# A change to a kernel

A Trainium2 kernel in raw Bass. Each change is traced through the code before it is run; then its result is given, and at the end why.

## The inputs

From the reference program:

~~~python
kernel_name = 'mk_vit_tower_cls_d1_tok_img768_r4_d9675c'
~~~

The reference program's inputs, by name, type and shape:

~~~text
x: float32 [128, 3, 64, 64]
cls_tok: float32 [1, 1, 192]
L0_tok_proj_weight: float32 [192, 3, 32, 32]
L0_tok_proj_bias: float32 [192]
L0_tok_pinv: float32 [256, 1024]
L0_attn_w_qkv: float32 [192, 576]
L0_attn_b_qkv: float32 [576]
L0_attn_w_out: float32 [192, 192]
L0_attn_b_out: float32 [192]
L0_ffn_in_weight: float32 [768, 192]
L0_ffn_in_bias: float32 [768]
L0_ffn_out_weight: float32 [768, 192]
~~~

## The kernel

This version passes the check below. Parts that the changes do not touch are left out, as marked.

~~~python
from contextlib import ExitStack
import concourse.bass as bass
from concourse import mybir
F32 = mybir.dt.float32
F32R = mybir.dt.float32r
ALU = mybir.AluOpType
ACT = mybir.ActivationFunctionType
AX = mybir.AxisListType
P = 128
E = 192
EH = E // 2
HEADS, DK = 12, 16
HH = HEADS // 2
B, C, PIX = 128, 3, 256
OLD = 1024
NP, NT = 16, 17
GB = 16
G = B // GB
GT = GB * NP
TILES = GT // P
CW = 2 * GB
QT = GB * NT
QW = QT + 32 - NT
SB = 8
STEPS = GB // SB
HK = HH * NT
HID = 768
HC = HID // P
XC = C * PIX // P
OC = OLD // P
EPS = 1e-5
SCALE = DK ** -0.5
WARM = 2
def vit_tower(nc, xt, wt, pinvt, pbias, cls, wqkv, bqkv, bv, wout, bout, win, bin_, w2, ident, hmask, v_dram, vcls_dram,
              out_p, out_c):
    with ExitStack() as ctx:
        def sb(name, shape, dt=F32):
            return ctx.enter_context(nc.sbuf_tensor(name, shape, dt))
        def pb(name):
            return ctx.enter_context(nc.psum_tensor(name, [P, 512], F32))
        def sem(name):
            return ctx.enter_context(nc.semaphore(name))
# ... lines 43 to 64 left out
        hb_s = sb("hb_s", [P, 4, TILES, E])
# ... lines 66 to 71 left out
        xn2 = sb("xn2", [P, TILES + 1, E])
        xs1 = sb("xs1", [P, TILES, 2, E], F32R)
        xs2 = sb("xs2", [P, TILES + 1, 2, E], F32R)
        xT1 = sb("xT1", [P, 3, GT + CW], F32R)
        xT2 = sb("xT2", [P, 3, GT + P], F32R)
# ... lines 77 to 89 left out
        cT = sb("cT", [EH, 2, 2, GT])
        cTc = sb("cTc", [EH, 2, B])
        h2 = sb("h2", [P, 2, TILES, E])
# ... lines 93 to 97 left out
        d_ps = [pb("d0"), pb("d1"), pb("d2"), pb("d3")]
        s_ps, a_ps = pb("s_ps"), pb("a_ps")
        v_ps = [pb("v0"), pb("v1")]
        fold_ps = [s_ps, a_ps, v_ps[0], v_ps[1]]
        def qkv_bank(p, f):
            return d_ps[(2, 3, 0 if p else 1)[f]]
        def half_bank(p, f, m):
            bank = (s_ps, a_ps)[f] if p == 0 and m == 1 else qkv_bank(p, f)
            return bank[:, 0:GT + CW] if p == 0 else bank[:, m * GT:(m + 1) * GT]
        def attn_bank(s):
            return v_ps[0] if s == 1 else a_ps
        def turn_bank(p, t):
            return d_ps[t + (2 if p else 0)]
        def ffn_bank(g, f):
            return d_ps[(3, 2 if g == G - 2 else 0, 1)[f]]
        w_in = [sem(f"w_in{k}") for k in range(OC)]
        x_in = [sem("x_in0"), sem("x_in1")]
        cls_in, small_in, wqkv_in, late_in, win_in = map(sem, ("cls_in", "small_in", "wqkv_in", "late_in", "win_in"))
        v_in = [sem("v_in0"), sem("v_in1")]
        v_stored, vcls_stored, vcls_in = map(sem, ("v_stored", "vcls_stored", "vcls_in"))
        out_done = [sem("out_done0"), sem("out_done1"), sem("out_done2")]
        pe_fold, pe_embed, pe_t1, pe_qk, pe_v, pe_s, pe_pt, pe_pv, pe_ct, pe_o, pe_t2, pe_f1, pe_f2 = map(sem, (
            "pe_fold", "pe_embed", "pe_t1", "pe_qk", "pe_v", "pe_s", "pe_pt", "pe_pv", "pe_ct", "pe_o", "pe_t2",
            "pe_f1", "pe_f2"))
        pe_cls_t = sem("pe_cls_t")
        act_x1, act_qk, act_exp, act_pt, act_ct, act_x2, act_g, act_hi1, act_hi2, act_w = map(sem, (
            "act_x1", "act_qk", "act_exp", "act_pt", "act_ct", "act_x2", "act_g", "act_hi1", "act_hi2", "act_w"))
        act_cls_x, act_cls_hi = map(sem, ("act_cls_x", "act_cls_hi"))
        dve_fold, dve_h, dve_xn, dve_lo, dve_k, dve_val, dve_sub, dve_cx, dve_h2, dve_xn2, dve_lo2, dve_out = map(sem, (
            "dve_fold", "dve_h", "dve_xn", "dve_lo", "dve_k", "dve_val", "dve_sub", "dve_cx", "dve_h2", "dve_xn2",
            "dve_lo2", "dve_out"))
        dve_ve, dve_chain, dve_cls_xn, dve_cls_lo, dve_cls_val, dve_init, dve_w = map(sem, (
            "dve_ve", "dve_chain", "dve_cls_xn", "dve_cls_lo", "dve_cls_val", "dve_init", "dve_w"))
        pool_rstd, pool_hb, pool_zero, pool_w = map(sem, ("pool_rstd", "pool_hb", "pool_zero", "pool_w"))
        ITER = range(-2, G + 1)
# ... lines 133 to 143 left out
        def _(sp):
            def load_x(g):
                if g >= 2:
                    sp.wait_ge(pe_embed, TILES * (g - 1))
                sp.dma_start(x_s[:, g % 2], xt[g]).then_inc(x_in[g % 2], 16)
# ... lines 149 to 162 left out
            def place_v(g):
                sp.wait_ge(dve_val, g + 1)
                sp.dma_start(v_dram[g].rearrange("(t p) e -> p t e", p=P), v_tok[:]).then_inc(v_stored, 16)
                if g >= 2:
                    sp.wait_ge(pe_pv, STEPS * (g - 1))
                sp.wait_ge(v_stored, 16 * (g + 1))
                for h in range(HH):
# ... lines 170 to 195 left out
        def _(pe):
            def mm(out, lhsT, rhs, start, stop):
                return pe.matmul(out, lhsT, rhs, start=start, stop=stop)
            def split_product(out, hi, lo, cols, xT, n):
                mm(out, hi[:, 0, cols], xT[:, 0, 0:n], True, False)
                mm(out, lo[:, 0, cols], xT[:, 0, 0:n], False, False)
                mm(out, lo[0:E - P, 1, cols], xT[0:E - P, 1, 0:n], False, False)
                mm(out, hi[:, 1, cols], xT[:, 1, 0:n], False, False)
                return mm(out, hi[:, 2, cols], xT[:, 2, 0:n], False, True)
            def fold(k):
                pe.wait_ge(w_in[k], 32 if k % 2 == 0 else 16)
                for ph in range(2):
                    for n in range(2):
                        last = mm(fold_ps[2 * ph + n][:, 0:288], pinv_s[:, k, ph * P:(ph + 1) * P],
                                  wt_s[:, k, n * 288:(n + 1) * 288], k == 0, k == OC - 1)
                        if k == OC - 1:
                            last.then_inc(pe_fold, 1)
            def embed(g, t, bank):
                if t == 0:
                    pe.wait_ge(x_in[g % 2], 16 * (g // 2 + 1))
                for c in range(XC):
                    last = mm(bank[:, 0:E], x_s[:, g % 2, c, t * P:(t + 1) * P], wf[:, c % 2, c // 2, :],
                              c == 0, c == XC - 1)
                last.then_inc(pe_embed, 1)
            def turn(bank, xs, t):
                src = xs[:, t].rearrange("p a e -> p (a e)")
                for c in range(3):
                    last = pe.transpose(bank[:, c * P:(c + 1) * P].bitcast(F32R), src[:, c * P:(c + 1) * P], id_r[:, :])
                return last
            def project_v(bank, t, at):
                cols, tok = slice(2 * E, 3 * E), slice(t * P, (t + 1) * P if t < TILES else GT + CW)
                out = bank[0:tok.stop - tok.start, at:at + E]
                x0, x1, x2 = (xT1[:, c, tok] for c in range(3))
                mm(out, x0, wqkv_hi[:, 0, cols], True, False)
                mm(out, x0, wqkv_lo[:, 0, cols], False, False)
                mm(out, xT1[0:E - P, 1, tok], wqkv_lo[0:E - P, 1, cols], False, False)
                mm(out, x1, wqkv_hi[:, 1, cols], False, False)
                return mm(out, x2, wqkv_hi[:, 2, cols], False, True)
            def project(g, f):
                n = GT + (CW if g == 0 else 0)
                for m in range(2):
                    last = split_product(half_bank(g, f, m)[0:EH, :], wqkv_hi, wqkv_lo,
                                         slice(f * E + m * EH, f * E + (m + 1) * EH), xT1, n)
                return last
            def scores(s):
                g = s // STEPS
                pe.wait_ge(dve_k, g + 1)
                pe.wait_ge(act_qk, 2 * g + 2)
                if s >= 1:
                    pe.wait_ge(dve_sub, s)
                for tl in range(2):
                    for j in range(4):
                        b = (s % STEPS) * SB + tl * 4 + j
                        for hf in range(2):
                            last = mm(s_ps[32 * j:32 * j + 32, tl * 204 + hf * HK:tl * 204 + (hf + 1) * HK],
                                      qT[:, g % 2, hf, b * NT:b * NT + 32], kbd[:, g % 2, hf, b, :], True, True)
                last.then_inc(pe_s, 1)
            def p_transposes(s):
                pe.wait_ge(act_exp, s + 1)
                if s >= 2:
                    pe.wait_ge(act_ct, s)
                for tl in range(2):
                    for hf in range(2):
                        last = pe.transpose(attn_bank(s)[0:HK, (tl * 2 + hf) * P:(tl * 2 + hf + 1) * P],
                                            pexp[:, tl, hf * HK:(hf + 1) * HK], id_s[:, :])
                last.then_inc(pe_pt, 1)
            def pv(s):
                g = s // STEPS
                pe.wait_ge(act_pt, s + 1)
                if s % STEPS == 0:
                    pe.wait_ge(v_in[g % 2], 16 * 2 * HH * (g // 2 + 1))
                if s == 0:
                    pe.wait_ge(vcls_in, 16 * HH)
                for tl in range(2):
                    for hf in range(2):
                        for j in range(4):
                            last = mm(attn_bank(s)[32 * j:32 * j + 32, tl * E + hf * EH:tl * E + (hf + 1) * EH],
                                      pT[:, s % 2, tl, hf, 32 * j:32 * j + 32],
                                      vbd[:, g % 2, (s % STEPS) * SB + tl * 4 + j, hf, :], True, True)
                last.then_inc(pe_pv, 1)
            def c_transposes(s):
                pe.wait_ge(dve_cx, s + 1)
                for tl in range(2):
                    for hf in range(2):
                        last = pe.transpose(attn_bank(s)[0:EH, (hf * 2 + tl) * P:(hf * 2 + tl + 1) * P],
                                            cx[:, tl, hf * EH:(hf + 1) * EH], id_s[:, :])
                last.then_inc(pe_ct, 1)
            def out_proj(bank, lhs, t):
                for kc in range(2):
                    last = mm(bank[:, 0:E], lhs[:, kc, t * P:(t + 1) * P], wout_s[:, kc, :], kc == 0, kc == 1)
                last.then_inc(pe_o, 1)
            def ffn1(bank, f):
                for m in range(2):
                    last = split_product(bank[:, m * GT:(m + 1) * GT], win_hi, win_lo,
                                         slice((2 * f + m) * P, (2 * f + m + 1) * P), xT2, GT)
                last.then_inc(pe_f1, 1)
            def ffn2(bank, t):
                for c in range(HC):
                    last = mm(bank[:, 0:E], gl[:, c, t * P:(t + 1) * P], w2_s[:, c, :], c == 0, c == HC - 1)
                last.then_inc(pe_f2, 1)
# ... lines 296 to 300 left out
            pe.wait_ge(dve_cls_lo, 1)
            turn(d_ps[0], xs1, 0).then_inc(pe_cls_t, 1)
            fold(4)
            fold(5)
            pe.wait_ge(act_cls_x, 1)
            pe.wait_ge(dve_w, 1)
            project_v(d_ps[2], TILES, 0).then_inc(pe_v, 1)
            fold(6)
            fold(7)
            pe.wait_ge(dve_fold, 4)
            def project_group(p, f):
                pe.wait_ge(act_x1, p + 1)
                if f < 2 and p == 0:
                    pe.wait_ge(dve_h, 2 * TILES)
                if f < 2:
                    project(p, f).then_inc(pe_qk, 1)
                else:
                    for t in range(TILES):
                        last = project_v(qkv_bank(p, f), t, t * E)
                    last.then_inc(pe_v, 1)
            def embed_group(a, t):
                if t == 0 and a >= 3:
                    pe.wait_ge(dve_h2, TILES * (a - 2))
                if a == 0:
                    pe.wait_ge(dve_cls_val, 1)
                if a == 2 and t == 1:
                    pe.wait_ge(dve_val, 1)
                embed(a, t, d_ps[t + (2 if a == 1 else 0)])
            def turn_group(p):
                pe.wait_ge(dve_lo, p + 1)
                if p == 0:
                    pe.wait_ge(dve_h, TILES)
                if p >= 3:
                    pe.wait_ge(dve_out, TILES * (p - 2))
                turn(turn_bank(p, 0), xs1, 0)
                turn(turn_bank(p, 1), xs1, 1).then_inc(pe_t1, 1)
            def second_ffn(e, t):
                if t == 0:
                    pe.wait_ge(act_g, 3 * e + 3)
                ffn2(d_ps[2 + t], t)
            for a in range(2):
                for t in range(TILES):
                    embed_group(a, t)
            turn_group(0)
            for f in (2, 1, 0):
                project_group(0, f)
            for i in range(G):
                prj, emb, fin = i + 1 < G, i + 2 < G, i >= 1
                p, a, d = i + 1, i + 2, i - 1
                s0, s1 = STEPS * i, STEPS * i + 1
                if i == 0:
                    embed_group(a, 0)
                scores(s0)
                if i == 0:
                    embed_group(a, 1)
                if i >= 2:
                    second_ffn(i - 2, 0)
                    if i < G - 1:
                        second_ffn(i - 2, 1)
                if fin:
                    if d == 0:
                        pe.wait_ge(late_in, 16 * 3)
                    pe.wait_ge(act_ct, STEPS * (d + 1))
                    pe.wait_ge(act_g, 3 * d)
                    out_proj(d_ps[0], cT[:, d % 2], 0)
                    out_proj(d_ps[1], cT[:, d % 2], 1)
                if prj:
                    turn_group(p)
                p_transposes(s0)
                if i == G - 1:
                    second_ffn(i - 2, 1)
                if emb and i >= 1:
                    embed_group(a, 0)
                if i == 0:
                    project_group(p, 1)
                    scores(s1)
                    pe.wait_ge(dve_h, TILES * a + 1)
                    project_group(p, 2)
                    p_transposes(s1)
                    project_group(p, 0)
                if i == G - 2:
                    project_group(p, 1)
                pv(s0)
                if i >= 1:
                    scores(s1)
                if emb and i >= 1:
                    embed_group(a, 1)
                if fin:
                    pe.wait_ge(dve_lo2, d + 1)
                    turn(v_ps[0], xs2, 0)
                    turn(v_ps[1], xs2, 1).then_inc(pe_t2, 1)
                c_transposes(s0)
                if emb and i >= 1:
                    project_group(p, 1)
                    pe.wait_ge(dve_h, TILES * a + 1)
                if prj and i >= 1:
                    project_group(p, 2)
                if i >= 1:
                    p_transposes(s1)
                if prj and i >= 1:
                    project_group(p, 0)
                if i == G - 1:
                    pe.wait_ge(act_ct, s0 + 1)
                    out_proj(d_ps[0], cT[:, i % 2], 0)
                    pe.wait_ge(dve_out, TILES * d)
                if fin and not emb:
                    pe.wait_ge(act_x2, d + 1)
                    if prj:
                        pe.wait_ge(act_qk, 2 * p + 1)
                    ffn1(d_ps[3], 0)
                pv(s1)
                if fin and emb:
                    pe.wait_ge(act_x2, d + 1)
                    if d == 0:
                        pe.wait_ge(pool_w, 1)
                    pe.wait_ge(act_qk, 2 * p + 1)
                    ffn1(d_ps[3], 0)
                if fin:
                    if prj:
                        pe.wait_ge(dve_val, p + 1)
                    if not emb:
                        ffn1(ffn_bank(d, 1), 1)
                c_transposes(s1)
                if fin:
                    if emb:
                        ffn1(ffn_bank(d, 1), 1)
                        pe.wait_ge(dve_h, TILES * a + 2)
                    ffn1(d_ps[1], 2)
                if i == G - 1:
                    pe.wait_ge(dve_lo2, G)
                    turn(d_ps[0], xs2, 2).then_inc(pe_t2, 1)
            def early_ffn(bank, chunks):
                for n, c in enumerate(chunks):
                    last = split_product(bank[:, n * P:(n + 1) * P], win_hi, win_lo, slice(c * P, (c + 1) * P),
                                         xT2[:, :, GT:GT + P], P)
                last.then_inc(pe_f1, 1)
            pe.wait_ge(act_ct, STEPS * G)
            out_proj(s_ps, cT[:, (G - 1) % 2], 1)
            out_proj(a_ps, cTc, 0)
            second_ffn(G - 2, 0)
            pe.wait_ge(act_x2, G)
            early_ffn(v_ps[0], range(4))
            early_ffn(v_ps[1], range(4, HC))
            pe.wait_ge(dve_lo2, G + 1)
            turn(d_ps[0], xs2, 0)
            turn(s_ps, xs2, 1).then_inc(pe_t2, 1)
            second_ffn(G - 2, 1)
            pe.wait_ge(act_g, 3 * (G - 1) + 2)
            ffn2(d_ps[1], 2)
            pe.wait_ge(act_x2, G + 1)
            pe.wait_ge(dve_out, TILES * (G - 1))
            for f in range(3):
                ffn1((d_ps[2], d_ps[3], a_ps)[f], f)
            for f in range(3):
                pe.wait_ge(act_g, 3 * (G - 1) + 2 + f + 1)
                for c in (2 * f, 2 * f + 1):
                    for t in range(2):
# ... lines 458 to 461 left out
        def _(act):
            act.dma_start(hcls[:], cls.partition_broadcast(P)).then_inc(cls_in, 16)
            act.dma_start(wqkv_raw[:], wqkv).then_inc(wqkv_in, 16)
            for dst, src in ((id_s[:], ident), (mask_s[:], hmask), (bqkv_s[:], bqkv),
                             (pbias_s[:], pbias.partition_broadcast(P)), (bout_s[:], bout.partition_broadcast(P)),
                             (bv_s[:], bv.partition_broadcast(P))):
                act.dma_start(dst, src).then_inc(small_in, 16)
            def exp(s):
                act.wait_ge(dve_sub, s + 1)
                if s >= 1:
                    act.wait_ge(pe_pt, s)
                act.activation(pexp[:], ssub[:], ACT.Exp, scale=SCALE).then_inc(act_exp, 1)
            def p_out(s):
                act.wait_ge(pe_pt, s + 1)
                act.activation(pT[:, s % 2].rearrange("p a b q -> p (a b q)"), attn_bank(s)[0:HK, :], ACT.Copy).then_inc(act_pt, 1)
            def c_out(s):
                g = s // STEPS
                act.wait_ge(pe_ct, s + 1)
                if s % STEPS == 0 and g >= 2:
                    act.wait_ge(pe_o, TILES * (g - 1))
                src = attn_bank(s)[0:EH, :].rearrange("p (h b q) -> p h b q", h=2, q=32)
                dst = cT[:, g % 2, :, (s % STEPS) * P:(s % STEPS + 1) * P].rearrange("p h (b q) -> p h b q", q=NP)
                act.activation(dst, src[:, :, :, 0:NP], ACT.Copy)
                act.activation(cTc[:, :, s * SB:(s + 1) * SB], src[:, :, :, NP], ACT.Copy).then_inc(act_ct, 1)
            def with_bias(f, m, src, dst):
                return act.activation(dst, src, ACT.Identity, bias=bqkv_s[:, 2 * f + m:2 * f + m + 1])
            def images(f, r, m):
                return (qT[:, r, m, 0:QT], kT[:, m, :])[f].rearrange("p (b t) -> p b t", t=NT)
            def qk_out(g, f):
                act.wait_ge(pe_qk, 2 * g + (1 if f == 1 else 2))
                if f == 0 and g >= 2:
                    act.wait_ge(pe_s, STEPS * (g - 1))
                if f == 1 and g >= 1:
                    act.wait_ge(dve_k, g)
                for m in range(2):
                    bank = half_bank(g, f, m)[0:EH, :]
                    last = with_bias(f, m, bank[:, 0:GT].rearrange("p (b t) -> p b t", t=NP),
                                     images(f, g % 2, m)[:, :, 0:NP])
                    if g == 0:
                        for r in range(2 if f == 0 else 1):
                            last = with_bias(f, m, bank[:, GT:GT + GB], images(f, r, m)[:, :, NP])
                last.then_inc(act_qk, 1)
            def turn_out(bank, xT, t):
                return act.activation(xT[:, :, t * P:(t + 1) * P],
                                      bank[:, 0:3 * P].rearrange("p (c t) -> p c t", c=3), ACT.Copy)
            def high(xs, xn, n, at=0):
                return act.activation(xs[:, at:at + n, 0, :], xn[:, at:at + n, :], ACT.Copy)
            def gelu(g, f):
                act.wait_ge(pe_f1, 3 * g + f + 1)
                if f == 0 and g >= 1:
                    act.wait_ge(pe_f2, TILES * g)
                for m in range(2):
                    last = act.activation(gl[:, 2 * f + m, 0:GT], ffn_bank(g, f)[:, m * GT:(m + 1) * GT],
                                          ACT.Gelu, bias=bin_s[:, 2 * f + m:2 * f + m + 1])
                last.then_inc(act_g, 1)
            act.wait_ge(small_in, 16 * 6)
            act.activation(id_r[:], id_s[:], ACT.Copy)
            act.wait_ge(dve_cls_xn, 1)
            high(xs1, xn1, 1).then_inc(act_cls_hi, 1)
            act.wait_ge(wqkv_in, 16)
            act.activation(wqkv_hi[:], wqkv_raw[:], ACT.Copy).then_inc(act_w, 1)
# ... lines 523 to 525 left out
            act.wait_ge(dve_init, 2)
            def turned_1(p):
                act.wait_ge(pe_t1, p + 1)
                if p >= 1:
                    act.wait_ge(pe_qk, 2 * p)
                    act.wait_ge(pe_v, p + 1)
                for t in range(TILES):
                    last = turn_out(turn_bank(p, t), xT1, t)
                last.then_inc(act_x1, 1)
            def high_1(a):
                act.wait_ge(dve_xn, a + 1)
                if a >= 1:
                    act.wait_ge(pe_t1, a)
                high(xs1, xn1, TILES).then_inc(act_hi1, 1)
            high_1(0)
            turned_1(0)
            high_1(1)
            qk_out(0, 1)
            qk_out(0, 0)
            for i in range(G):
                prj, emb, fin = i + 1 < G, i + 2 < G, i >= 1
                p, a, d = i + 1, i + 2, i - 1
                s0, s1 = STEPS * i, STEPS * i + 1
                exp(s0)
                if prj:
                    turned_1(p)
                p_out(s0)
                if i == 0:
                    qk_out(p, 1)
                    high_1(a)
                if i == 1:
                    act.wait_ge(win_in, 16)
                    act.activation(win_hi[:], win_raw, ACT.Copy).then_inc(act_w, 1)
                if fin:
                    act.wait_ge(dve_xn2, d + 1)
                    if d >= 1:
                        act.wait_ge(pe_t2, d)
                    high(xs2, xn2, TILES).then_inc(act_hi2, 1)
                if i == G - 2:
                    qk_out(p, 1)
                exp(s1)
                if i == 0:
                    p_out(s1)
                    qk_out(p, 0)
                if fin:
                    act.wait_ge(pe_t2, d + 1)
                    if d >= 1:
                        act.wait_ge(pe_f1, 3 * d)
                    turn_out(v_ps[0], xT2, 0)
                    turn_out(v_ps[1], xT2, 1).then_inc(act_x2, 1)
                c_out(s0)
                if emb and i >= 1:
                    qk_out(p, 1)
                if i >= 1:
                    p_out(s1)
                if emb and i >= 1:
                    high_1(a)
                if prj and i >= 1:
                    qk_out(p, 0)
                if i == G - 1:
                    act.wait_ge(dve_xn2, G)
                    high(xs2, xn2, 1, at=2).then_inc(act_hi2, 1)
                if i == 0:
                    c_out(s1)
                if fin:
                    if d == 0:
                        act.wait_ge(late_in, 16 * 3)
                    gelu(d, 0)
                    if not emb:
                        gelu(d, 1)
                    c_out(s1)
                    if emb:
                        gelu(d, 1)
                    gelu(d, 2)
            act.wait_ge(pe_t2, G)
            turn_out(d_ps[0], xT2, 2).then_inc(act_x2, 1)
            act.wait_ge(dve_xn2, G + 1)
            act.wait_ge(pe_t2, G - 1)
            high(xs2, xn2, 2).then_inc(act_hi2, 1)
            for bank, part in ((v_ps[0], range(4)), (v_ps[1], range(4, HC))):
                act.wait_ge(pe_f1, 3 * (G - 1) + (1 if part[0] == 0 else 2))
                for n, c in enumerate(part):
                    last = act.activation(gl[:, c, GT:GT + P], bank[:, n * P:(n + 1) * P], ACT.Gelu,
                                          bias=bin_s[:, c:c + 1])
                last.then_inc(act_g, 1)
            act.wait_ge(pe_t2, G + 1)
            act.wait_ge(pe_f1, 3 * (G - 1))
            turn_out(d_ps[0], xT2, 0)
            turn_out(s_ps, xT2, 1).then_inc(act_x2, 1)
            act.wait_ge(pe_f2, TILES * (G - 1))
            for f in range(3):
                act.wait_ge(pe_f1, 3 * (G - 1) + 2 + f + 1)
                for m in range(2):
                    last = act.activation(gl[:, 2 * f + m, 0:GT], (d_ps[2], d_ps[3], a_ps)[f][:, m * GT:(m + 1) * GT],
                                          ACT.Gelu, bias=bin_s[:, 2 * f + m:2 * f + m + 1])
                last.then_inc(act_g, 1)
        @block.vector
        def _(dve):
            linked = [0]
            def link(ins):
                linked[0] += 1
                ins.then_inc(dve_chain, 1)
                dve.wait_ge(dve_chain, linked[0])
            def stats(src, ln, n, at=0):
                for t in range(at, at + n):
                    link(dve.bn_stats(st[:, ln, t, :], src(t)))
                for t in range(at, at + n):
                    ins = dve.bn_aggr(mv[:, ln, t, :], st[:, ln, t, :])
                link(ins)
                dve.tensor_scalar(ve[:, ln, at:at + n], mv[:, ln, at:at + n, 1], EPS, None,
                                  ALU.add).then_inc(dve_ve, 1)
            def normalise(src, dst, ln, n, what, at=0):
                dve.wait_ge(pool_rstd, nth[what])
                for t in range(at, at + n):
                    ins = dve.tensor_scalar(dst[:, t, :], src(t), mv[:, ln, t, 0:1], rstd[:, ln, t:t + 1],
                                            ALU.subtract, ALU.mult)
                return ins
            def low(xs, xn, n, at=0):
                return dve.tensor_tensor(xs[:, at:at + n, 1, :], xn[:, at:at + n, :],
                                         xs[:, at:at + n, 0, :].bitcast(F32), ALU.subtract)
            def softmax_top(s):
                dve.wait_ge(pe_s, s + 1)
                sc = s_ps[:, 0:2 * HEADS * NT].rearrange("p (h k) -> p h k", k=NT)
                link(dve.tensor_reduce(smax[:], sc, AX.X, ALU.max))
                if s >= 1:
                    dve.wait_ge(act_exp, s)
                dve.tensor_tensor(ssub[:].rearrange("p a (h k) -> p (a h) k", k=NT), sc,
                                  smax[:].unsqueeze(2).to_broadcast([P, 2 * HEADS, NT]),
                                  ALU.subtract).then_inc(dve_sub, 1)
            def softmax_sum(s):
                dve.wait_ge(act_exp, s + 1)
                link(dve.tensor_reduce(ssum[:], pexp[:].rearrange("p a (h k) -> p (a h) k", k=NT), AX.X, ALU.add))
                dve.reciprocal(rinv[:], ssum[:]).then_inc(dve_chain, 1)
                linked[0] += 1
                return linked[0]
            def context(s, summed):
                dve.wait_ge(pe_pv, s + 1)
                dve.wait_ge(dve_chain, summed)
                if s >= 1:
                    dve.wait_ge(pe_ct, s)
                dve.tensor_tensor(cx[:].rearrange("p a (h d) -> p (a h) d", d=DK),
                                  attn_bank(s)[:, 0:2 * E].rearrange("p (h d) -> p h d", d=DK),
                                  rinv[:].unsqueeze(2).to_broadcast([P, 2 * HEADS, DK]),
                                  ALU.mult).then_inc(dve_cx, 1)
            def masks(g):
                dve.wait_ge(act_qk, 2 * g + 1)
                if g >= 2:
                    dve.wait_ge(pe_s, STEPS * (g - 1))
                for h in range(HH):
                    ins = dve.tensor_scalar(
                        kbd[:, g % 2, :, :, h * NT:(h + 1) * NT].rearrange("p a b t -> p (a b) t"),
                        kT[:].rearrange("p a (b t) -> p (a b) t", t=NT), mask_s[:, h:h + 1], None, ALU.mult)
                ins.then_inc(dve_k, 1)
            def values(g):
                dve.wait_ge(pe_v, g + 2)
                if g >= 1:
                    dve.wait_ge(v_stored, 16 * g)
                dve.tensor_tensor(v_tok[:], qkv_bank(g, 2)[:, 0:TILES * E].rearrange("p (t e) -> p t e", e=E),
                                  bv_s[:].unsqueeze(1).to_broadcast([P, TILES, E]), ALU.add).then_inc(dve_val, 1)
            dve.memset(cT[:, 0].rearrange("p h t -> p (h t)"), 0.0).then_inc(dve_init, 1)
            dve.memset(mhalf[:], -0.5)
            for r in range(2):
# ... lines 688 to 691 left out
            stats(lambda t: hcls[:], 0, 1)
            normalise(lambda t: hcls[:], xn1, 0, 1, ("cls", 0)).then_inc(dve_cls_xn, 1)
            dve.wait_ge(act_cls_hi, 1)
            low(xs1, xn1, 1).then_inc(dve_cls_lo, 1)
            dve.wait_ge(act_w, 1)
            dve.tensor_tensor(wqkv_lo[:], wqkv_raw[:, 0:2], wqkv_hi[:, 0:2].bitcast(F32),
                              ALU.subtract).then_inc(dve_w, 1)
            dve.wait_ge(small_in, 16 * 6)
            dve.wait_ge(pe_v, 1)
            dve.tensor_tensor(vcls[:], d_ps[2][0:CW, 0:E], bv_s[0:CW, :], ALU.add).then_inc(dve_cls_val, 1)
            for n in range(4):
                dve.wait_ge(pe_fold, n + 1)
                dve.tensor_copy(wf[:, n // 2].rearrange("p c e -> p (c e)")[:, (n % 2) * 288:(n % 2 + 1) * 288],
                                fold_ps[n][:, 0:288]).then_inc(dve_fold, 1)
            def embedded(a, t):
                dve.wait_ge(pe_embed, TILES * a + t + 1)
                if a >= 1 and t == 0:
                    dve.wait_ge(pool_hb, a)
                dve.tensor_tensor(h_s[:, t, :], d_ps[t + (2 if a == 1 else 0)][:, 0:E], pbias_s[:],
                                  ALU.add).then_inc(dve_h, 1)
            def norm_stats_1(a):
                dve.wait_ge(dve_h, TILES * (a + 1))
                stats(lambda t: h_s[:, t, :], 0, TILES)
            def norm_1(a):
                if a >= 1:
                    dve.wait_ge(act_hi1, a)
                normalise(lambda t: h_s[:, t, :], xn1, 0, TILES, ("ln1", a)).then_inc(dve_xn, 1)
            def low_1(a):
                dve.wait_ge(dve_xn, a + 1)
                dve.wait_ge(act_hi1, a + 1)
                low(xs1, xn1, TILES).then_inc(dve_lo, 1)
            def finished(e, t):
                if e >= 2 and t == 0:
                    dve.wait_ge(out_done[e % 2], 16 * (e // 2))
                dve.wait_ge(pe_f2, TILES * e + t + 1)
                dve.tensor_tensor(os_[:, e % 2, t, :], d_ps[2 + t][:, 0:E], h2[:, e % 2, t, :],
                                  ALU.add).then_inc(dve_out, 1)
            for t in range(TILES):
                embedded(0, t)
# ... lines 731 to 734 left out
                embedded(1, t)
            norm_stats_1(1)
            norm_1(1)
            values(0)
            masks(0)
            low_1(1)
            for i in range(G):
                prj, emb, fin = i + 1 < G, i + 2 < G, i >= 1
                p, a, d = i + 1, i + 2, i - 1
                s0, s1 = STEPS * i, STEPS * i + 1
                if i == 0:
                    embedded(a, 0)
                softmax_top(s0)
                if i == 0:
                    embedded(a, 1)
                if i >= 2:
                    finished(i - 2, 0)
                summed = softmax_sum(s0)
                if 2 <= i < G - 1:
                    finished(i - 2, 1)
                if i == 0:
                    norm_stats_1(a)
                    norm_1(a)
                    softmax_top(s1)
                    masks(p)
                    values(p)
                if fin:
                    dve.wait_ge(pool_hb, d + 1)
                    for t in range(TILES):
                        dve.wait_ge(pe_o, TILES * d + t + 1)
                        dve.tensor_tensor(h2[:, d % 2, t, :], d_ps[t][:, 0:E], hb_s[:, d % 4, t, :],
                                          ALU.add).then_inc(dve_h2, 1)
                    dve.wait_ge(dve_h2, TILES * (d + 1))
                    stats(lambda t: h2[:, d % 2, t, :], 1, TILES)
                    if d >= 1:
                        dve.wait_ge(act_hi2, d)
                    normalise(lambda t: h2[:, d % 2, t, :], xn2, 1, TILES, ("ln2", d)).then_inc(dve_xn2, 1)
                    dve.wait_ge(dve_xn2, d + 1)
                if i == G - 1:
                    finished(i - 2, 1)
                if emb and i >= 1:
                    embedded(a, 0)
                context(s0, summed)
                if fin:
                    dve.wait_ge(act_hi2, d + 1)
                    low(xs2, xn2, TILES).then_inc(dve_lo2, 1)
                if i >= 1:
                    softmax_top(s1)
                if emb and i >= 1:
                    embedded(a, 1)
                    norm_stats_1(a)
                summed = softmax_sum(s1)
                if emb and i >= 1:
                    norm_1(a)
                if prj and i >= 1:
                    masks(p)
                if i == G - 1:
                    dve.wait_ge(pe_o, TILES * i + 1)
                    dve.wait_ge(pool_hb, i + 1)
                    link(dve.tensor_tensor(h2[:, i % 2, 0, :], d_ps[0][:, 0:E], hb_s[:, i % 4, 0, :], ALU.add))
                    stats(lambda t: h2[:, i % 2, 0, :], 1, 1, at=2)
                    normalise(lambda t: h2[:, i % 2, 0, :], xn2, 1, 1, ("early", 0), at=2).then_inc(dve_xn2, 1)
                    dve.wait_ge(dve_xn2, G)
                    dve.wait_ge(act_hi2, G)
                    low(xs2, xn2, 1, at=2).then_inc(dve_lo2, 1)
                context(s1, summed)
                if prj and i >= 1:
                    values(p)
                if emb:
                    low_1(a)
            d = G - 1
            last_h2 = [h2[:, d % 2, 1, :], h2c[:]]
            for t in range(2):
                dve.wait_ge(pe_o, TILES * d + t + 2)
                ins = dve.tensor_tensor(last_h2[t], (s_ps, a_ps)[t][:, 0:E], (hb_s[:, d % 4, 1, :], hbcls[:])[t],
                                        ALU.add)
            link(ins)
            stats(lambda t: last_h2[t], 1, 2)
            dve.wait_ge(act_hi2, G - 1)
            normalise(lambda t: last_h2[t], xn2, 1, 2, ("ln2", d)).then_inc(dve_xn2, 1)
            finished(G - 2, 0)
            dve.wait_ge(dve_xn2, G + 1)
            dve.wait_ge(act_hi2, G + 1)
            low(xs2, xn2, 2).then_inc(dve_lo2, 1)
            finished(G - 2, 1)
            dve.wait_ge(out_done[d % 2], 16 * (d // 2))
            dve.wait_ge(pe_f2, TILES * d + 1)
            dve.tensor_tensor(os_[:, d % 2, 0, :], d_ps[1][:, 0:E], h2[:, d % 2, 0, :], ALU.add).then_inc(dve_out, 1)
            for t in range(2):
                dve.wait_ge(pe_f2, TILES * d + t + 2)
                dve.tensor_tensor((os_[:, d % 2, 1, :], osc[:])[t], v_ps[t][:, 0:E], last_h2[t],
                                  ALU.add).then_inc(dve_out, 1)
        @block.gpsimd
        def _(pool):
            def inverse_root(ln, n, what, at=0):
                pool.wait_ge(dve_ve, nth[what])
                pool.tensor_tensor(rstd[:, ln, at:at + n], ve[:, ln, at:at + n], mhalf[:, 0:n],
                                   ALU.pow).then_inc(pool_rstd, 1)
# ... lines 833 to 838 left out
            for i in ITER:
# ... lines 840 to 842 left out
                if d == 0:
                    pool.wait_ge(act_w, 2)
                    pool.tensor_tensor(win_lo[:], win_raw[:, 0:2], win_hi[:, 0:2].bitcast(F32),
                                       ALU.subtract).then_inc(pool_w, 1)
                if i == G - 1:
                    inverse_root(1, 1, ("early", 0), at=2)
                if a < G:
                    inverse_root(0, TILES, ("ln1", a))
                    pool.tensor_tensor(hb_s[:, a % 4], h_s[:], bout_s[:].unsqueeze(1).to_broadcast([P, TILES, E]),
                                       ALU.add).then_inc(pool_hb, 1)
def kernel(x, cls_tok, L0_tok_proj_weight, L0_tok_proj_bias, L0_tok_pinv, L0_attn_w_qkv, L0_attn_b_qkv,
           L0_attn_w_out, L0_attn_b_out, L0_ffn_in_weight, L0_ffn_in_bias, L0_ffn_out_weight):
# ... lines 855 to 857 left out
    def lay(a):
        return np.ascontiguousarray(a)
    def chunks(w):
        return np.concatenate([w, w], axis=0).reshape(3, P, -1).transpose(1, 0, 2)
# ... lines 862 to 880 left out
    args = [nc.dram_tensor(n, a.shape, F32, kind="ExternalInput").ap() for n, a in arrays.items()]
    v_dram = nc.dram_tensor("v_dram", [G, GT, E], F32, kind="Internal").ap()
    vcls_dram = nc.dram_tensor("vcls_dram", [CW, E], F32, kind="Internal").ap()
    out_p = nc.dram_tensor("out_p", [G, P, TILES, E], F32, kind="ExternalOutput").ap()
    out_c = nc.dram_tensor("out_c", [B, E], F32, kind="ExternalOutput").ap()
# ... lines 886 to 890 left out
~~~

## The check

Each version is built for the chip and then run in the instruction-level simulator with its race detector on. The run must end, and the outputs must be finite and agree with the reference within bounds. A version can fail by a data race, a semaphore race, a deadlock, NaN or inf, wrong values, a read of memory that it has not written, or a refusal by the build. The simulator fills memory that was never written with NaN and refuses most reads of bytes that still belong to an earlier tile. The race detector takes semaphore waits and drains, with what follows from them, as order. Queue order serves between TensorE's matmuls and transposes, except in the row-tile case below; on another engine it does not order a compute instruction's write after an earlier compute instruction's read, whatever the distance. It also counts as data races, when nothing orders them, two engines on one PSUM bank and 32-partition quadrant, reads included; two matmuls from different row tiles of one tiling mode into one bank and quadrant; and two Pool instructions in which different Q7 cores both read or both write the same 16 partitions, the cores being counted from each operand's start partition. A wait on an engine's compute instruction covers its earlier compute instructions. Most reads of SBUF or PSUM bytes last written under another tensor's name are refused, padding included.

## Change 1, to the kernel above

~~~diff
--- before.py
+++ after.py
@@ -107,8 +107,10 @@
         def attn_bank(s):
             return v_ps[0] if s == 1 else a_ps
         def turn_bank(p, t):
-            return d_ps[t + (2 if p else 0)]
+            return (v_ps[t] if p >= 2 else d_ps[t + 2 * p])
         def ffn_bank(g, f):
+            if g == G - 3 and f == 2:
+                return v_ps[1]
             return d_ps[(3, 2 if g == G - 2 else 0, 1)[f]]
         w_in = [sem(f"w_in{k}") for k in range(OC)]
         x_in = [sem("x_in0"), sem("x_in1")]
@@ -312,6 +314,10 @@
                 pe.wait_ge(act_x1, p + 1)
                 if f < 2 and p == 0:
                     pe.wait_ge(dve_h, 2 * TILES)
+                if f < 2 and p >= 3:
+                    pe.wait_ge(dve_out, TILES * (p - 2))
+                if f == 2 and p >= 2:
+                    pe.wait_ge(dve_h2, TILES * (p - 1))
                 if f < 2:
                     project(p, f).then_inc(pe_qk, 1)
                 else:
@@ -330,8 +336,10 @@
                 pe.wait_ge(dve_lo, p + 1)
                 if p == 0:
                     pe.wait_ge(dve_h, TILES)
+                if p == 1:
+                    pe.wait_ge(act_qk, 2)
                 if p >= 3:
-                    pe.wait_ge(dve_out, TILES * (p - 2))
+                    pe.wait_ge(act_x2, p - 2)
                 turn(turn_bank(p, 0), xs1, 0)
                 turn(turn_bank(p, 1), xs1, 1).then_inc(pe_t1, 1)
             def second_ffn(e, t):
@@ -350,82 +358,90 @@
                 s0, s1 = STEPS * i, STEPS * i + 1
                 if i == 0:
                     embed_group(a, 0)
+                    embed_group(a, 1)
+                    turn_group(p)
                 scores(s0)
                 if i == 0:
-                    embed_group(a, 1)
-                if i >= 2:
+                    project_group(p, 1)
+                    pe.wait_ge(dve_h, TILES * a + 1)
+                    project_group(p, 2)
+                    p_transposes(s0)
+                    scores(s1)
+                    project_group(p, 0)
+                    pv(s0)
+                    p_transposes(s1)
+                    c_transposes(s0)
+                    pv(s1)
+                    continue
+                if i == 1:
+                    c_transposes(s0 - 1)
+                if prj and i >= 2:
+                    turn_group(p)
+                if 2 <= i < G - 1:
                     second_ffn(i - 2, 0)
-                    if i < G - 1:
-                        second_ffn(i - 2, 1)
-                if fin:
-                    if d == 0:
-                        pe.wait_ge(late_in, 16 * 3)
-                    pe.wait_ge(act_ct, STEPS * (d + 1))
-                    pe.wait_ge(act_g, 3 * d)
-                    out_proj(d_ps[0], cT[:, d % 2], 0)
-                    out_proj(d_ps[1], cT[:, d % 2], 1)
-                if prj:
+                    second_ffn(i - 2, 1)
+                if i == G - 1:
+                    ffn1(ffn_bank(i - 2, 2), 2)
+                if d == 0:
+                    pe.wait_ge(late_in, 16 * 3)
+                pe.wait_ge(act_ct, STEPS * (d + 1))
+                pe.wait_ge(act_g, 3 * d - (1 if i == G - 1 else 0))
+                out_proj(d_ps[0], cT[:, d % 2], 0)
+                out_proj(d_ps[1], cT[:, d % 2], 1)
+                if i == 1:
                     turn_group(p)
                 p_transposes(s0)
-                if i == G - 1:
-                    second_ffn(i - 2, 1)
-                if emb and i >= 1:
+                if emb:
                     embed_group(a, 0)
-                if i == 0:
-                    project_group(p, 1)
-                    scores(s1)
-                    pe.wait_ge(dve_h, TILES * a + 1)
-                    project_group(p, 2)
-                    p_transposes(s1)
-                    project_group(p, 0)
-                if i == G - 2:
+                elif prj:
                     project_group(p, 1)
                 pv(s0)
-                if i >= 1:
-                    scores(s1)
-                if emb and i >= 1:
+                scores(s1)
+                if emb:
                     embed_group(a, 1)
-                if fin:
+                elif prj:
+                    project_group(p, 2)
+                else:
+                    second_ffn(i - 2, 0)
+                if emb:
                     pe.wait_ge(dve_lo2, d + 1)
                     turn(v_ps[0], xs2, 0)
                     turn(v_ps[1], xs2, 1).then_inc(pe_t2, 1)
                 c_transposes(s0)
-                if emb and i >= 1:
+                if not emb:
+                    pe.wait_ge(dve_lo2, d + 1)
+                    turn(v_ps[0], xs2, 0)
+                    turn(v_ps[1], xs2, 1).then_inc(pe_t2, 1)
+                if emb:
                     project_group(p, 1)
                     pe.wait_ge(dve_h, TILES * a + 1)
-                if prj and i >= 1:
                     project_group(p, 2)
-                if i >= 1:
-                    p_transposes(s1)
-                if prj and i >= 1:
+                p_transposes(s1)
+                if prj:
                     project_group(p, 0)
-                if i == G - 1:
+                else:
+                    second_ffn(i - 2, 1)
                     pe.wait_ge(act_ct, s0 + 1)
                     out_proj(d_ps[0], cT[:, i % 2], 0)
+                pv(s1)
+                pe.wait_ge(act_x2, d + 1)
+                if d == 0:
+                    pe.wait_ge(pool_w, 1)
+                if prj:
+                    pe.wait_ge(act_qk, 2 * p + 1)
+                else:
                     pe.wait_ge(dve_out, TILES * d)
-                if fin and not emb:
-                    pe.wait_ge(act_x2, d + 1)
-                    if prj:
-                        pe.wait_ge(act_qk, 2 * p + 1)
-                    ffn1(d_ps[3], 0)
-                pv(s1)
-                if fin and emb:
-                    pe.wait_ge(act_x2, d + 1)
-                    if d == 0:
-                        pe.wait_ge(pool_w, 1)
-                    pe.wait_ge(act_qk, 2 * p + 1)
-                    ffn1(d_ps[3], 0)
-                if fin:
-                    if prj:
-                        pe.wait_ge(dve_val, p + 1)
-                    if not emb:
-                        ffn1(ffn_bank(d, 1), 1)
+                ffn1(d_ps[3], 0)
+                if prj:
+                    pe.wait_ge(dve_val, p + 1)
+                if not emb:
+                    ffn1(ffn_bank(d, 1), 1)
                 c_transposes(s1)
-                if fin:
-                    if emb:
-                        ffn1(ffn_bank(d, 1), 1)
-                        pe.wait_ge(dve_h, TILES * a + 2)
-                    ffn1(d_ps[1], 2)
+                if emb:
+                    ffn1(ffn_bank(d, 1), 1)
+                    pe.wait_ge(dve_h, TILES * a + 2)
+                if i != G - 2:
+                    ffn1(ffn_bank(d, 2), 2)
                 if i == G - 1:
                     pe.wait_ge(dve_lo2, G)
                     turn(d_ps[0], xs2, 2).then_inc(pe_t2, 1)
@@ -546,56 +562,62 @@
                 prj, emb, fin = i + 1 < G, i + 2 < G, i >= 1
                 p, a, d = i + 1, i + 2, i - 1
                 s0, s1 = STEPS * i, STEPS * i + 1
+                if i >= 2 and prj:
+                    turned_1(p)
                 exp(s0)
-                if prj:
+                if i == 1:
                     turned_1(p)
+                if i == 0:
+                    turned_1(p)
+                    qk_out(p, 1)
+                    p_out(s0)
+                    exp(s1)
+                    high_1(a)
+                    qk_out(p, 0)
+                    p_out(s1)
+                    c_out(s0)
+                    c_out(s1)
+                    continue
                 p_out(s0)
-                if i == 0:
-                    qk_out(p, 1)
-                    high_1(a)
+                if i == G - 1:
+                    gelu(i - 2, 2)
                 if i == 1:
                     act.wait_ge(win_in, 16)
                     act.activation(win_hi[:], win_raw, ACT.Copy).then_inc(act_w, 1)
-                if fin:
-                    act.wait_ge(dve_xn2, d + 1)
-                    if d >= 1:
-                        act.wait_ge(pe_t2, d)
-                    high(xs2, xn2, TILES).then_inc(act_hi2, 1)
+                act.wait_ge(dve_xn2, d + 1)
+                if d >= 1:
+                    act.wait_ge(pe_t2, d)
+                high(xs2, xn2, TILES).then_inc(act_hi2, 1)
                 if i == G - 2:
                     qk_out(p, 1)
                 exp(s1)
-                if i == 0:
-                    p_out(s1)
+                if not emb:
+                    c_out(s0)
+                act.wait_ge(pe_t2, d + 1)
+                if d >= 1:
+                    act.wait_ge(pe_f1, 3 * d)
+                turn_out(v_ps[0], xT2, 0)
+                turn_out(v_ps[1], xT2, 1).then_inc(act_x2, 1)
+                if emb:
+                    c_out(s0)
+                    qk_out(p, 1)
+                p_out(s1)
+                if emb:
+                    high_1(a)
+                if prj:
                     qk_out(p, 0)
-                if fin:
-                    act.wait_ge(pe_t2, d + 1)
-                    if d >= 1:
-                        act.wait_ge(pe_f1, 3 * d)
-                    turn_out(v_ps[0], xT2, 0)
-                    turn_out(v_ps[1], xT2, 1).then_inc(act_x2, 1)
-                c_out(s0)
-                if emb and i >= 1:
-                    qk_out(p, 1)
-                if i >= 1:
-                    p_out(s1)
-                if emb and i >= 1:
-                    high_1(a)
-                if prj and i >= 1:
-                    qk_out(p, 0)
+                if d == 0:
+                    act.wait_ge(late_in, 16 * 3)
+                gelu(d, 0)
+                if not emb:
+                    gelu(d, 1)
+                c_out(s1)
+                if emb:
+                    gelu(d, 1)
                 if i == G - 1:
                     act.wait_ge(dve_xn2, G)
                     high(xs2, xn2, 1, at=2).then_inc(act_hi2, 1)
-                if i == 0:
-                    c_out(s1)
-                if fin:
-                    if d == 0:
-                        act.wait_ge(late_in, 16 * 3)
-                    gelu(d, 0)
-                    if not emb:
-                        gelu(d, 1)
-                    c_out(s1)
-                    if emb:
-                        gelu(d, 1)
+                if i != G - 2:
                     gelu(d, 2)
             act.wait_ge(pe_t2, G)
             turn_out(d_ps[0], xT2, 2).then_inc(act_x2, 1)
@@ -744,63 +766,71 @@
                 s0, s1 = STEPS * i, STEPS * i + 1
                 if i == 0:
                     embedded(a, 0)
-                softmax_top(s0)
-                if i == 0:
                     embedded(a, 1)
-                if i >= 2:
-                    finished(i - 2, 0)
-                summed = softmax_sum(s0)
-                if 2 <= i < G - 1:
-                    finished(i - 2, 1)
-                if i == 0:
+                    softmax_top(s0)
                     norm_stats_1(a)
                     norm_1(a)
+                    summed = softmax_sum(s0)
                     softmax_top(s1)
                     masks(p)
                     values(p)
-                if fin:
-                    dve.wait_ge(pool_hb, d + 1)
-                    for t in range(TILES):
-                        dve.wait_ge(pe_o, TILES * d + t + 1)
-                        dve.tensor_tensor(h2[:, d % 2, t, :], d_ps[t][:, 0:E], hb_s[:, d % 4, t, :],
-                                          ALU.add).then_inc(dve_h2, 1)
-                    dve.wait_ge(dve_h2, TILES * (d + 1))
-                    stats(lambda t: h2[:, d % 2, t, :], 1, TILES)
-                    if d >= 1:
-                        dve.wait_ge(act_hi2, d)
-                    normalise(lambda t: h2[:, d % 2, t, :], xn2, 1, TILES, ("ln2", d)).then_inc(dve_xn2, 1)
-                    dve.wait_ge(dve_xn2, d + 1)
+                    context(s0, summed)
+                    summed = softmax_sum(s1)
+                    low_1(a)
+                    context(s1, summed)
+                    continue
+                softmax_top(s0)
+                if 2 <= i < G - 1:
+                    finished(i - 2, 0)
+                if i >= 2:
+                    summed = softmax_sum(s0)
+                if 2 <= i < G - 1:
+                    finished(i - 2, 1)
+                dve.wait_ge(pool_hb, d + 1)
+                for t in range(TILES):
+                    dve.wait_ge(pe_o, TILES * d + t + 1)
+                    dve.tensor_tensor(h2[:, d % 2, t, :], d_ps[t][:, 0:E], hb_s[:, d % 4, t, :],
+                                      ALU.add).then_inc(dve_h2, 1)
+                dve.wait_ge(dve_h2, TILES * (d + 1))
+                stats(lambda t: h2[:, d % 2, t, :], 1, TILES)
+                if i == 1:
+                    summed = softmax_sum(s0)
+                if d >= 1:
+                    dve.wait_ge(act_hi2, d)
+                normalise(lambda t: h2[:, d % 2, t, :], xn2, 1, TILES, ("ln2", d)).then_inc(dve_xn2, 1)
+                dve.wait_ge(dve_xn2, d + 1)
+                if emb:
+                    embedded(a, 0)
+                context(s0, summed)
+                dve.wait_ge(act_hi2, d + 1)
+                low(xs2, xn2, TILES).then_inc(dve_lo2, 1)
+                softmax_top(s1)
+                if emb:
+                    embedded(a, 1)
+                    norm_stats_1(a)
+                if i == G - 2:
+                    values(p)
+                if i == G - 1:
+                    finished(i - 2, 0)
+                summed = softmax_sum(s1)
+                if emb:
+                    norm_1(a)
+                if prj:
+                    masks(p)
                 if i == G - 1:
                     finished(i - 2, 1)
-                if emb and i >= 1:
-                    embedded(a, 0)
-                context(s0, summed)
-                if fin:
-                    dve.wait_ge(act_hi2, d + 1)
-                    low(xs2, xn2, TILES).then_inc(dve_lo2, 1)
-                if i >= 1:
-                    softmax_top(s1)
-                if emb and i >= 1:
-                    embedded(a, 1)
-                    norm_stats_1(a)
-                summed = softmax_sum(s1)
-                if emb and i >= 1:
-                    norm_1(a)
-                if prj and i >= 1:
-                    masks(p)
-                if i == G - 1:
                     dve.wait_ge(pe_o, TILES * i + 1)
                     dve.wait_ge(pool_hb, i + 1)
                     link(dve.tensor_tensor(h2[:, i % 2, 0, :], d_ps[0][:, 0:E], hb_s[:, i % 4, 0, :], ALU.add))
                     stats(lambda t: h2[:, i % 2, 0, :], 1, 1, at=2)
+                context(s1, summed)
+                if i == G - 1:
                     normalise(lambda t: h2[:, i % 2, 0, :], xn2, 1, 1, ("early", 0), at=2).then_inc(dve_xn2, 1)
                     dve.wait_ge(dve_xn2, G)
                     dve.wait_ge(act_hi2, G)
                     low(xs2, xn2, 1, at=2).then_inc(dve_lo2, 1)
-                context(s1, summed)
-                if prj and i >= 1:
+                if emb:
                     values(p)
-                if emb:
                     low_1(a)
             d = G - 1
             last_h2 = [h2[:, d % 2, 1, :], h2c[:]]
~~~

### Trace

1. Hunks in diff order.
   - `turn_bank`: p=0 gives d0/d1, p=1 gives d2/d3, p>=2 gives v0/v1. `ffn_bank(5, 2)` becomes v1.
   - `project_group`: new waits on `dve_out` and `dve_h2`.
   - `turn_group`: waits on `act_qk` 2 for p=1 and on `act_x2` for p>=3.
   - PE loop: trip 0 becomes a straight sequence with `continue`. `c_transposes(1)` moves to trip 1, `ffn1(5, 2)` to trip 7, and `second_ffn(5, *)` later in trip 7.
   - Scalar loop: the same reshaping. `turned_1` precedes `exp` from trip 2, `c_out(s0)` moves in trips 6 and 7, and `gelu(5, 2)` goes to trip 7.
   - Vector loop: trip 0 is straight, `softmax_sum(2)` follows the ln2 stats, `values(7)` is earlier, and `finished(5, *)` and the early normalise are later.

2. PE trip 0. `embed_group(2, 0)` writes d0, whose reader `turned_1(0)` was covered by `act_x1` 1. Tile 1 writes d1 after `dve_val` 1, and group 0's V is in d1. `turn_group(1)` writes d2/d3 after `act_qk` 2, so `qk_out(0, *)` has read d2, d3, s_ps and a_ps. `scores(0)` is safe by the same wait. `project_group(1, 1)` into d3 waits on `act_x1` 2, and `project_group(1, 2)` into d0 waits on `dve_h` 5, which is `embedded(2, 0)`. These accesses are ordered.

3. Can trip 0 lock?
   - Scalar: exp0, turned_1(1), qk_out(1,1), p_out0, exp1, high_1(2), qk_out(1,0), p_out1, c_out0, c_out1.
   - Vector: embedded twice, top0, ln1(2), sum0, top1, masks(1), values(1), context0, sum1, low_1(2), context1.
   - PE: scores0, project(1,1), project(1,2), p_t0, scores1, project(1,0), pv0, p_t1, c_t0, pv1.
   - `top1` needs `pe_s` 2, issued after p_t0, which needs exp0 only. `values(1)` needs `pe_v` 3, already issued. `context0` needs pv0, which needs p_out0. `c_out(1)` needs `pe_ct` 2 from trip 1, reached after `scores(2)` with `dve_k` 2, `act_qk` 4 and `dve_sub` 2, all earlier. No cycle appears.

4. Is d0 still held by `values(1)` when trip 1's `out_proj` writes it? PE waits for `act_ct` 2, which follows `pe_ct` 2, then `dve_cx` 2, then `context(1)`, and Vector issues that after `values(1)`. The completion wait covers earlier instructions, so it closes.

5. v banks in trip 1. `turn_group(2)` writes v0/v1. `attn_bank(1)` is v0; its last reader `c_out(1)` is covered by `act_ct` 2, and `context(1)` by `dve_cx` 2. Does `turn(v_ps[0], xs2, 0)` overwrite before `turned_1(2)` has read? PE waits for `dve_lo2` 1, Vector's `low` waited for `act_hi2` 1, and that `high` follows `turned_1(2)` on Scalar. Covered.

6. Middle trip i=2 (p=3, a=4, d=1). `turn_group(3)` waits on `act_x2` 1, so both xs2 evacuations are done. `turned_1(3)` waits on `pe_qk` 6 and `pe_v` 4, both issued in trip 1, and on `pe_t1` 4 from `turn_group(3)`, which PE issues ahead of `p_transposes(4)`, so putting it before `exp(4)` is safe. `second_ffn(0, *)` writes d2/d3: `act_qk` 6 in `scores(4)` covers d2, `act_g` 3 covers d3. `project_group(3, 1)` and `(3, 0)` wait on `dve_out` 2, both `finished(0, *)`. `project_group(3, 2)` waits on `dve_h2` 4, and the `dve_h` 9 wait covers the embed read of d0.

7. Vector scratch. Could `reciprocal` overwrite `rinv` under a context still reading? The `link` on the preceding reduce waits for that reduce's own increment, which covers the earlier context. `ssum` is protected by `dve.wait_ge(dve_chain, summed)`. Each `softmax_top(s)` still follows `softmax_sum(s-1)`, so `exp(s)`, waiting on `dve_sub` s+1, cannot overwrite `pexp` under its reader. `smax` is reused only after `pe_s` s+1, behind `dve_sub` s. In trip 1, `softmax_sum(2)` between stats and normalise changes no `ve`, `mv` or `rstd`.

8. h_s and xn1. `embedded(3, 0)` rewrites h_s after `low_1(2)` waited on `dve_xn` 3, while `pool_hb` 3 covers Pool's read. `norm_1(2)` rewrites xn1 after the stats links cover `low_1(1)`, with `act_hi1` 2 for Scalar.

9. Trip 6 (p=7, d=5). `project_group(7, 1)` waits on `dve_out` 10. `project_group(7, 2)` writes d0 after `dve_h2` 12, the reads of `out_proj(5)`. `values(7)` needs `pe_v` 9, issued after `scores(13)`, and `v_stored` 112, group 6's store. `scores(13)` waits on `dve_sub` 13 only. `p_transposes(13)` needs `act_ct` 13, and Scalar's `c_out(12)` follows `exp(13)`, whose scores are already issued. `ffn1(d_ps[3], 0)` has `act_qk` 15; `ffn1` into d0 has `dve_val` 8. Closed.

10. Trip 7. `ffn1(v_ps[1], 2)` raises `pe_f1` to 18; v1's reader `turn_out` was covered by `act_x2` 6 in trip 6. `out_proj(6)` needs `act_g` 17: `gelu(5, 1)` freed d0, and d1 was freed by `dve_h2` 12. `gelu(5, 2)` reads v1, and `second_ffn(5, 0)` waits for `act_g` 18 before the xs2 turn rewrites v1. The new xT2 write waits on `pe_f1` 18, so the late ffn1 has read the old data. `gelu(6, 0)` waits on `pe_f2` 12.

11. Trip 7 progress. `finished(5, 0)` needs `pe_f2` 11, issued after `scores(15)`. `finished(5, 1)` needs 12, after `p_transposes(15)`, which needs `act_exp` 16 and `act_ct` 15; Scalar's `c_out(14)` precedes its `pe_t2` 7 wait. PE's `dve_out` 12 then opens. Vector's early add needs `pe_o` 15, issued before `pv(15)`. `context(15)` now precedes the early normalise, so `c_out(15)` can finish before Scalar waits on `dve_xn2` 8. `h2[:, 1, 0]` is rewritten only after links following `finished(5, 0)`.

12. Ends and counts. `pe_t2` reaches 8, `act_hi2` 8, `act_g` 21 and `pe_f1` 21, matching the tail constants. Stats order stays ln2(d), ln1(a), then early after ln2(6), so `nth` fits the printed Pool order. The deciding lines of SP's loop and Pool's loop head are partly left out; the printed `place_v` waits remain satisfiable in order. No tensor grows.

13. No open fault remains. The riskiest new access is trip 7's v1 use by `ffn1(5, 2)`; `pe.wait_ge(act_x2, d + 1)` in trip 6 closes its write, and the `act_g` 18 wait in `second_ffn` closes its reuse. The forecast is a pass, with residual risk in the left-out SP order.

Verdict before the run: it passes the check (chance of passing: 88 in 100).

### Result

The version passed the check.

## Why change 1 passed

A near version failed with a data race:

~~~text
PsumBankConflict: PSUM bank conflict (core 0): DVE READ(d3) and the earlier PE WRITE(d3) both use PSUM bank 3, partitions 0-31, and nothing orders them: the earlier instruction is PE instruction #1167 and engine DVE is only synchronized with PE instructions through #1152.
Prior Instruction I-1619 :  PE Matmult out=[dt.float32@d3_set+256:[[512, 96], [1, 256]]] in=[dt.float32r@xT1_set:[[864, 128], [1, 256]], dt.float32r@wqkv_lo_set+288:[[1152, 128], [1, 96]]] start_tensor_calc=False stop_tensor_calc=False tile_size=(128, 128) tile_position=(0, 0) 
[cut]
~~~

From that version to this one:

~~~diff
--- before.py
+++ after.py
@@ -315,4 +315,8 @@
                 if f < 2 and p == 0:
                     pe.wait_ge(dve_h, 2 * TILES)
+                if f < 2 and p >= 3:
+                    pe.wait_ge(dve_out, TILES * (p - 2))
+                if f == 2 and p >= 2:
+                    pe.wait_ge(dve_h2, TILES * (p - 1))
                 if f < 2:
                     project(p, f).then_inc(pe_qk, 1)
~~~

The change most easily breaks at PE trip 6, where `project_group(7, 1)` writes d3 right after `p_transposes(12)`. Vector's `finished(4, 1)` reads `d_ps[2 + t]`, which is d3. Before the change `turn_group` held `pe.wait_ge(dve_out, TILES * (p - 2))`; now it waits on `act_x2`, which says nothing about those reads. The replacement is `if f < 2 and p >= 3` with the same `dve_out` wait in `project_group`: for p=7 it is 10, the count after `finished(4, 1)`.

The near version lacks it. Its message shows a PE write at `d3_set+256` with weights at `wqkv_lo_set+288`; 192+96=288, so this is f=1, m=1. The Vector reader is not named; likely it is `finished(4, 1)`. In trips 2 to 5 the wait on `dve_lo2` before `turn(v_ps[0], xs2, 0)` already stands ahead of the projection and follows `finished` on Vector, so trip 6 is the exposed one.

The rule comes from the message and the PSUM page: two engines on one bank and quadrant need an order. The companion `dve_h2` wait, 12 at p=7, likewise orders `project_group(7, 2)` on d0 after the h2 add. Omitting that one alone was not run.

On a chip. No chip run of this version is shown, and a pass in the simulator leaves that open.

The trace in hindsight. The forecast was right. Step 9 decided it: `dve_out` 10 and `dve_h2` 12 at p=7 are correct, and they are the waits the near version lacks. Step 6 is also correct for p=3, though `dve_lo2` 2 covers those reads as well.

Step 9 has one false phrase: "`scores(13)` waits on `dve_sub` 13 only". It also waits on `dve_k` 7 and `act_qk` 14; both were already met for `scores(12)`, so the conclusion stands.

Step 13 ranked trip 7's v1 use as riskiest; the near run points to d3 in trip 6. Step 12's `nth` and Pool order, and step 13's SP doubt, rested on left-out lines. The pass settles both for the simulator.

To carry over. When a reordered schedule moves a transpose to other PSUM banks and drops its wait, check that each later writer of the old bank still waits for the other engine's last read, especially in trips whose branch skips the waits that otherwise cover it.
